# A change to a kernel

A Trainium2 kernel in Tile. Each change is traced through the code before it is run; then its result is given, and at the end why.

## The kernel

This version passes the check below. Lines that stand in the diff are not repeated here, as marked.

~~~python
# ... lines 1 to 3 stand in the diff
import concourse.tile as tile
from concourse import mybir
from concourse._compat import with_exitstack
from concourse.masks import make_identity
F32 = mybir.dt.float32
AF = mybir.ActivationFunctionType
ALU = mybir.AluOpType
AX = mybir.AxisListType
P = 128
S = 1024
NT = S // P
DQ = 512
NQ = DQ // P
DC = 384
NC_ = DC // P
H = 16
HD0 = 64
INNER = H * HD0
# ... lines 22 to 45 stand in the diff
    for i, n in enumerate(("gamma", "beta", "norm_w")):
        nc.scalar.dma_start(cols[:, i, :], a[n])
    bo = const.tile([P, DQ], F32, name="bo")
    nc.scalar.dma_start(bo, a["bo"].partition_broadcast(P))
    cos = const.tile([P, NT, HD1], F32, name="cos")
# ... lines 51 to 234 stand in the diff
            nc.vector.tensor_mul(heads(t1), heads(pp), spread(c_))
            nc.vector.tensor_mul(heads(t2)[:, :, :, :hd], heads(pp)[:, :, :, hd:], spread(s_[:, :, :hd]))
# ... lines 237 to 243 stand in the diff
            nc.gpsimd.tensor_scalar_max(sm, ss, EPS_L2 * EPS_L2)
            ri = sb.tile([P, nh], F32, tag="ri", bufs=2, name=f"{name}_r{t0}")
            rsqrt(ri, sm)
            nc.gpsimd.tensor_mul(
                t2.rearrange("p (h d) -> p h d", d=HD1),
# ... lines 249 to 254 stand in the diff
                    nc.tensor.transpose(
                        pt[:, (g * TH + i) * P : (g * TH + i + 1) * P],
# ... lines 257 to 342 stand in the diff
    emb = np.concatenate([freqs, freqs], axis=-1)
    cos, sin = np.cos(emb).astype(np.float32), np.sin(emb).astype(np.float32)
    sin[:, : HD1 // 2] *= -1
    return [np.ascontiguousarray(v.reshape(NT, P, HD1).transpose(1, 0, 2)) for v in (cos, sin)]
def kernel(**inputs):
    import concourse.bacc as bacc
    from concourse.bass_utils import run_bass_kernel_spmd as run
    def by_feature(v):
        return np.ascontiguousarray(np.asarray(v).reshape(NQ, P).T)
    L0, L1 = "L0_xattn_", "L1_xattn_"
    given = {n: np.ascontiguousarray(inputs[n]) for n in ("x", "ctx_768")}
    given |= {n: np.ascontiguousarray(inputs[L0 + n]) for n in ("Wq", "Wk", "Wv", "Wo", "bo")}
    given |= {n: by_feature(inputs[L0 + n]) for n in ("gamma", "beta")}
    given |= {n: np.ascontiguousarray(inputs[L1 + n]) for n in ("wq", "wkv", "wout")}
    given["norm_w"] = by_feature(inputs[L1 + "norm_w"])
    given["cos"], given["sin"] = _rope_tables()
    nc = bacc.Bacc("TRN2", target_bir_lowering=False, num_devices=1)
    arrays = {f"in_{n}_dram": v for n, v in given.items()}
    aps = {n: nc.dram_tensor(f"in_{n}_dram", v.shape, F32, kind="ExternalInput").ap() for n, v in given.items()}
    out = nc.dram_tensor("out_0_dram", given["x"].shape, F32, kind="ExternalOutput").ap()
    with tile.TileContext(nc) as tc:
        xattn_kernel(tc, aps, out)
    r = run(nc, [arrays], core_ids=[0])
    return r.results[0]["out_0_dram"]
~~~

## The check

Each version is built for the chip and then run in the instruction-level simulator with its race detector on. The run must end, and the outputs must be finite and agree with the reference within bounds. A version can fail by a data race, a semaphore race, a deadlock, NaN or inf, wrong values, a read of memory that it has not written, or a refusal by the build. The simulator fills memory that was never written with NaN and refuses most reads of bytes that still belong to an earlier tile. Tile gives a tile its slot at its first write; tiles of one tag take their slots in the order in which the code first writes them, while other ready work may be reordered; a deadlock over slots is found when the kernel is built.

## Change 1, to the kernel above

~~~diff
--- before.py
+++ after.py
@@ -1,3 +1,4 @@
+from collections import deque
 from contextlib import ExitStack
 import numpy as np
 import concourse.bass as bass
@@ -22,24 +23,53 @@
 NPAIR = INNER // P
 HD1 = 32
 NGRP = DQ // P
+FH = DQ // 2
 EPS = 1e-5
 EPS_L2 = 1e-12
+class Units:
+    def __init__(self):
+        self.todo = deque()
+        self.owed = 0.0
+    def add(self, units):
+        self.todo.extend(units)
+    def total(self):
+        return sum(c for c, _ in self.todo)
+    def fill(self, us):
+        self.owed += us
+        while self.todo and self.owed > 0:
+            c, f = self.todo.popleft()
+            f()
+            self.owed -= c
+        if not self.todo:
+            self.owed = min(self.owed, 0.0)
+    def drain(self):
+        while self.todo:
+            self.todo.popleft()[1]()
+        self.owed = 0.0
 @with_exitstack
 def xattn_kernel(ctx: ExitStack, tc: tile.TileContext, a: dict, out: bass.AP):
     nc = tc.nc
     x, c = a["x"], a["ctx_768"]
     B = x.shape[0]
     const = ctx.enter_context(tc.tile_pool(name="const", bufs=1))
-    wts = ctx.enter_context(tc.tile_pool(name="wts", bufs=1))
     sb = ctx.enter_context(tc.tile_pool(name="sb", bufs=2))
     ps_s = ctx.enter_context(tc.tile_pool(name="ps_s", bufs=2, space=bass.MemoryType.PSUM))
-    ps_1 = ctx.enter_context(tc.tile_pool(name="ps_1", bufs=4, space=bass.MemoryType.PSUM))
+    ps_t = ctx.enter_context(tc.tile_pool(name="ps_t", bufs=2, space=bass.MemoryType.PSUM))
+    ps_f = ctx.enter_context(tc.tile_pool(name="ps_f", bufs=2, space=bass.MemoryType.PSUM))
+    ctx.enter_context(tc.manual_schedule())
     def bank(name):
-        return ps_1.tile([P, 512], F32, tag="bank", name=name)
+        return ps_f.tile([P, 512], F32, tag="f", name=name)
+    def tbank(name):
+        return ps_t.tile([P, 512], F32, tag="t", name=name)
+    turn = [0]
+    def evac(dst, src):
+        turn[0] ^= 1
+        if turn[0]:
+            nc.scalar.copy(dst, src)
+        else:
+            nc.vector.tensor_copy(dst, src)
     ident = const.tile([P, P], F32, name="ident")
     make_identity(nc, ident)
-    ones = const.tile([P, HD0], F32, name="ones")
-    nc.gpsimd.memset(ones, 1.0)
     nhalf = const.tile([P, 16], F32, name="nhalf")
     nc.gpsimd.memset(nhalf, -0.5)
     cols = const.tile([P, 3, NQ], F32, name="cols")
@@ -51,184 +81,286 @@
     nc.scalar.dma_start(cos, a["cos"])
     sin = const.tile([P, NT, HD1], F32, name="sin")
     nc.scalar.dma_start(sin, a["sin"])
-    wkv = wts.tile([P, NC_, 2 * DQ], F32, name="wkv")
-    wq1 = wts.tile([P, NQ, DQ], F32, name="wq1")
-    wo0 = wts.tile([P, NPAIR, DQ], F32, name="wo0")
-    wo1 = wts.tile([P, NGRP, DQ], F32, name="wo1")
-    def load_resident():
-        nc.scalar.dma_start(wo0, a["Wo"].rearrange("(n p) m -> p n m", p=P))
-        nc.scalar.dma_start(wkv, a["wkv"].rearrange("(n p) m -> p n m", p=P))
-        nc.scalar.dma_start(wq1, a["wq"].rearrange("(n p) m -> p n m", p=P))
-        nc.scalar.dma_start(wo1, a["wout"].rearrange("(n p) m -> p n m", p=P))
     def rsqrt(o, v):
         nc.gpsimd.tensor_tensor(o, v, nhalf[:, : v.shape[1]], ALU.pow)
-    def project_T(dst, w, src, nk, name):
-        for h in range(2):
-            pp = bank(f"{name}_{h}")
-            for k in range(nk):
-                nc.tensor.matmul(pp, w[:, k, :], src[h][:, k, :], start=k == 0, stop=k == nk - 1)
-            nc.any.tensor_copy(dst[:, h * 512 : (h + 1) * 512], pp)
-    def add_projection(xt, lhs, w, t, n, name):
-        pp = bank(name)
-        for i in range(n):
-            nc.tensor.matmul(pp, lhs[i][:, t * P : (t + 1) * P], w[:, i, :], start=i == 0, stop=i == n - 1)
-        nc.vector.tensor_add(xt, xt, pp)
-    def load_batch(b):
-        xt = []
-        ct = []
-        for h in range(2):
+    def context_units(b, ct):
+        raws = {}
+        def load(h):
             for t in range(4 * h, 4 * h + 4):
-                xt.append(sb.tile([P, DQ], F32, tag="x", bufs=8, name=f"x_{b}_{t}"))
-                nc.sync.dma_start(xt[t], x[b, t * P : (t + 1) * P, :])
-            raw = sb.tile([P, 4, DC], F32, tag="wide", bufs=3, name=f"c_{b}_{h}")
-            nc.sync.dma_start(raw, c[b, h * 512 : (h + 1) * 512, :].rearrange("(t p) d -> p t d", p=P))
-            cT = sb.tile([P, NC_, 512], F32, tag="ctxT", bufs=2, name=f"cT_{b}_{h}")
-            for k in range(NC_):
-                pp = bank(f"ptc_{b}_{h}_{k}")
-                for t in range(4):
-                    nc.tensor.transpose(pp[:, t * P : (t + 1) * P], raw[:, t, k * P : (k + 1) * P], ident)
-                nc.any.tensor_copy(cT[:, k, :], pp)
-            ct.append(cT)
-        return xt, ct
-    def norm_T(xt, b, layer):
+                raws[t] = sb.tile([P, DC], F32, tag="row", bufs=5, name=f"c_{b}_{t}")
+                nc.sync.dma_start(raws[t], c[b, t * P : (t + 1) * P, :])
+        def turn_over(h, k):
+            if k == 0:
+                ct.append(sb.tile([P, NC_, 512], F32, tag="ctxT", bufs=2, name=f"cT_{b}_{h}"))
+            pp = bank(f"ptc_{b}_{h}_{k}")
+            for t in range(4):
+                nc.tensor.transpose(pp[:, t * P : (t + 1) * P], raws[4 * h + t][:, k * P : (k + 1) * P], ident)
+            evac(ct[h][:, k, :], pp)
         res = []
         for h in range(2):
-            xh = sb.tile([P, 4, DQ], F32, tag="wide", bufs=3, name=f"xh{layer}_{b}_{h}")
+            res.append((0.0, lambda h=h: load(h)))
+            res += [(0.45, lambda h=h, k=k: turn_over(h, k)) for k in range(NC_)]
+        return res
+    def norm_units(b, layer, hT, rows):
+        got = {}
+        def stats(h):
+            src = rows(h)
             rs = sb.tile([P, 4], F32, tag="rs", bufs=2, name=f"rs{layer}_{b}_{h}")
+            xn = []
             if layer == 0:
                 mv = sb.tile([P, 4, 2], F32, tag="mv", bufs=2, name=f"mv_{b}_{h}")
                 for t in range(4):
                     st = sb.tile([P, 6], F32, tag="st", bufs=2, name=f"st_{b}_{h}_{t}")
-                    nc.vector.bn_stats(st, xt[4 * h + t])
+                    nc.vector.bn_stats(st, src[t])
                     nc.vector.bn_aggr(mv[:, t, :], st)
                 ve = sb.tile([P, 4], F32, tag="ve", bufs=2, name=f"ve_{b}_{h}")
                 nc.gpsimd.tensor_scalar(ve, mv[:, :, 1], 1.0, EPS, ALU.mult, ALU.add)
                 rsqrt(rs, ve)
                 for t in range(4):
                     nc.vector.tensor_scalar(
-                        xh[:, t, :], xt[4 * h + t], mv[:, t, 0:1], rs[:, t : t + 1], ALU.subtract, ALU.mult
+                        src[t], src[t], mv[:, t, 0:1], rs[:, t : t + 1], ALU.subtract, ALU.mult
                     )
-                    nc.gpsimd.tensor_add(xt[4 * h + t], xt[4 * h + t], bo)
+                xn = src
             else:
                 ss = sb.tile([P, 4], F32, tag="ve", bufs=2, name=f"ss_{b}_{h}")
                 for t in range(4):
-                    nc.scalar.activation(xh[:, t, :], xt[4 * h + t], AF.Square, accum_out=ss[:, t : t + 1])
+                    xn.append(sb.tile([P, DQ], F32, tag="row", bufs=5, name=f"xn_{b}_{h}_{t}"))
+                    nc.scalar.activation(xn[t], src[t], AF.Square, accum_out=ss[:, t : t + 1])
                 ms = sb.tile([P, 4], F32, tag="ms", bufs=2, name=f"ms_{b}_{h}")
                 nc.gpsimd.tensor_scalar(ms, ss, 1.0 / DQ, EPS, ALU.mult, ALU.add)
                 rsqrt(rs, ms)
                 for t in range(4):
-                    nc.vector.tensor_scalar_mul(xh[:, t, :], xt[4 * h + t], rs[:, t : t + 1])
-            hT = sb.tile([P, NQ, 512], F32, tag="hT", bufs=2, name=f"hT{layer}_{b}_{h}")
-            for k in range(NQ):
-                pp = bank(f"pth{layer}_{b}_{h}_{k}")
-                for t in range(4):
-                    nc.tensor.transpose(pp[:, t * P : (t + 1) * P], xh[:, t, k * P : (k + 1) * P], ident)
-                if layer == 0:
-                    nc.scalar.activation(
-                        hT[:, k, :], pp, AF.Identity, bias=cols[:, 1, k : k + 1], scale=cols[:, 0, k : k + 1]
-                    )
-                else:
-                    nc.vector.tensor_scalar_mul(hT[:, k, :], pp, cols[:, 2, k : k + 1])
-            res.append(hT)
-        return res
-    def load_pair_weights(b, p):
+                    nc.vector.tensor_scalar_mul(xn[t], src[t], rs[:, t : t + 1])
+            got[h] = xn
+        def turn_over(h, k):
+            if k == 0:
+                hT.append(sb.tile([P, NQ, 512], F32, tag="hT", bufs=2, name=f"hT{layer}_{b}_{h}"))
+            pp = bank(f"pth{layer}_{b}_{h}_{k}")
+            for t in range(4):
+                nc.tensor.transpose(pp[:, t * P : (t + 1) * P], got[h][t][:, k * P : (k + 1) * P], ident)
+            if layer == 0:
+                nc.scalar.activation(
+                    hT[h][:, k, :], pp, AF.Identity, bias=cols[:, 1, k : k + 1], scale=cols[:, 0, k : k + 1]
+                )
+            else:
+                nc.vector.tensor_scalar_mul(hT[h][:, k, :], pp, cols[:, 2, k : k + 1])
+        return [
+            [(0.0, lambda h=h: stats(h))] + [(0.45, lambda h=h, k=k: turn_over(h, k)) for k in range(NQ)]
+            for h in range(2)
+        ]
+    def load_rows(b):
+        def rows(h):
+            res = []
+            for t in range(4 * h, 4 * h + 4):
+                r = sb.tile([P, DQ], F32, tag="row", bufs=5, name=f"xr_{b}_{t}")
+                nc.sync.dma_start(r, x[b, t * P : (t + 1) * P, :])
+                res.append(r)
+            return res
+        return rows
+    def load_x(b, xt):
+        for t in range(NT):
+            xt.append(sb.tile([P, DQ], F32, tag="x", bufs=8, name=f"x_{b}_{t}"))
+            nc.sync.dma_start(xt[t], x[b, t * P : (t + 1) * P, :])
+            nc.gpsimd.tensor_add(xt[t], xt[t], bo)
+    def add_units(xt, lhs, w, name, cs, then=None):
+        n = len(cs)
+        def one(t, i, pp=[None]):
+            if i == 0:
+                pp[0] = bank(f"{name}_{t}")
+            nc.tensor.matmul(
+                pp[0], lhs(cs[i])[:, t * P : (t + 1) * P], w(cs[i]), start=i == 0, stop=i == n - 1
+            )
+            if i == n - 1:
+                nc.vector.tensor_add(xt[t], xt[t], pp[0])
+                if then is not None:
+                    then(t)
+        return [[(0.86, lambda t=t, i=i: one(t, i)) for i in range(n)] for t in range(NT)]
+    def pair_load(b, p):
         w = sb.tile([P, NQ + 2 * NC_, P], F32, tag="wpair", bufs=2, name=f"w_{b}_{p}")
         f = slice(p * P, (p + 1) * P)
         nc.sync.dma_start(w[:, :NQ, :], a["Wq"][:, f].rearrange("(n p) m -> p n m", p=P))
         nc.sync.dma_start(w[:, NQ : NQ + NC_, :], a["Wk"][:, f].rearrange("(n p) m -> p n m", p=P))
         nc.sync.dma_start(w[:, NQ + NC_ :, :], a["Wv"][:, f].rearrange("(n p) m -> p n m", p=P))
         return w
-    QB = 256
-    def pair0(b, p, hT, ct):
-        w = load_pair_weights(b, p)
+    def pair_units(b, p, w, hT, ct, res):
         n = f"{b}_{p}"
-        kT = sb.tile([P, S], F32, tag="qk", bufs=5, name=f"kT0_{n}")
-        project_T(kT, w[:, NQ : NQ + NC_, :], ct, NC_, f"pk0_{n}")
-        v = sb.tile([P, NT, P], F32, tag="v", bufs=2, name=f"v0_{n}")
-        for h in range(2):
-            pp = bank(f"pv0_{n}_{h}")
-            for t in range(4):
-                for k in range(NC_):
+        def project(what, src, w0, nk, h, k, st={}):
+            if h == 0 and k == 0:
+                res[what] = sb.tile([P, S], F32, tag="qk", bufs=6, name=f"{what}0_{n}")
+            if k == 0:
+                st["pp"] = bank(f"p{what}0_{n}_{h}")
+            nc.tensor.matmul(st["pp"], w[:, w0 + k, :], src[h][:, k, :], start=k == 0, stop=k == nk - 1)
+            if k == nk - 1:
+                evac(res[what][:, h * 512 : (h + 1) * 512], st["pp"])
+        def values(h, t, st={}):
+            if h == 0 and t == 0:
+                res["v"] = sb.tile([P, NT, P], F32, tag="v", bufs=2, name=f"v0_{n}")
+            if t == 0:
+                st["pp"] = bank(f"pv0_{n}_{h}")
+            for k in range(NC_):
+                nc.tensor.matmul(
+                    st["pp"][:, t * P : (t + 1) * P],
+                    ct[h][:, k, t * P : (t + 1) * P],
+                    w[:, NQ + NC_ + k, :],
+                    start=k == 0,
+                    stop=k == NC_ - 1,
+                )
+            if t == 3:
+                evac(res["v"][:, 4 * h : 4 * h + 4, :].rearrange("p t f -> p (t f)"), st["pp"])
+        return (
+            [(0.86, lambda h=h, k=k: project("kT", ct, NQ, NC_, h, k)) for h in range(2) for k in range(NC_)]
+            + [(0.86, lambda h=h, k=k: project("qT", hT, 0, NQ, h, k)) for h in range(2) for k in range(NQ)]
+            + [(0.66, lambda h=h, t=t: values(h, t)) for h in range(2) for t in range(4)]
+        )
+    BQ = 2
+    r = [slice(j * HD0, (j + 1) * HD0) for j in range(2)]
+    class Attention0:
+        def __init__(self, b, units):
+            self.b, self.u = b, units
+            self.turned = None
+            self.blocks = deque()
+            self.e, self.rb, self.eT = {}, {}, {}
+        def scores(self, p, i, pr):
+            n = f"{self.b}_{p}_{i}"
+            sc = [ps_s.tile([P, S], F32, tag="s", name=f"s0_{n}_{j}") for j in range(2)]
+            for kb in range(2):
+                for j in range(2):
                     nc.tensor.matmul(
-                        pp[:, t * P : (t + 1) * P],
-                        ct[h][:, k, t * P : (t + 1) * P],
-                        w[:, NQ + NC_ + k, :],
-                        start=k == 0,
-                        stop=k == NC_ - 1,
+                        sc[j][:, kb * 512 : (kb + 1) * 512],
+                        pr["qT"][r[j], i * P : (i + 1) * P],
+                        pr["kT"][r[j], kb * 512 : (kb + 1) * 512],
+                        start=True,
+                        stop=True,
                     )
-            nc.any.tensor_copy(v[:, 4 * h : 4 * h + 4, :].rearrange("p t f -> p (t f)"), pp)
-        qT = sb.tile([P, S], F32, tag="qk", bufs=5, name=f"qT0_{n}")
-        project_T(qT, w[:, :NQ, :], hT, NQ, f"pq0_{n}")
-        vals = sb.tile([P, S], F32, tag="vals", bufs=5, name=f"vals0_{n}")
-        for qb in range(S // QB):
-            eT = [sb.tile([P, NT, QB], F32, tag="wide", bufs=3, name=f"eT_{n}_{qb}_{j}") for j in range(2)]
-            rT = bank(f"rT_{n}_{qb}")
-            for i in range(QB // P):
-                q0 = qb * QB + i * P
-                rb = sb.tile([P, P], F32, tag="rb", bufs=2, name=f"rb_{n}_{qb}_{i}")
-                sc = []
-                for j in range(2):
-                    sc.append(ps_s.tile([P, S], F32, tag="s", name=f"s0_{n}_{qb}_{i}_{j}"))
-                r = [slice(j * HD0, (j + 1) * HD0) for j in range(2)]
-                for kb in range(2):
-                    for j in range(2):
-                        nc.tensor.matmul(
-                            sc[j][:, kb * 512 : (kb + 1) * 512],
-                            qT[r[j], q0 : q0 + P],
-                            kT[r[j], kb * 512 : (kb + 1) * 512],
-                            start=True,
-                            stop=True,
-                        )
-                for j in range(2):
-                    m = sb.tile([P, 1], F32, tag="m", bufs=4, name=f"m_{n}_{qb}_{i}_{j}")
-                    nc.vector.tensor_reduce(m, sc[j], AX.X, ALU.max, negate=True)
-                    e = sb.tile([P, S], F32, tag="e", bufs=3, name=f"e0_{n}_{qb}_{i}_{j}")
-                    l = sb.tile([P, 1], F32, tag="l", bufs=4, name=f"l_{n}_{qb}_{i}_{j}")
-                    nc.scalar.activation(e, sc[j], AF.Exp, bias=m, accum_out=l)
-                    li = sb.tile([P, 1], F32, tag="li", bufs=4, name=f"li_{n}_{qb}_{i}_{j}")
-                    nc.vector.reciprocal(li, l)
-                    nc.gpsimd.tensor_scalar(rb[:, r[j]], ones, li, HD0**-0.5, ALU.mult, ALU.mult)
-                    for g in range(2):
-                        pp = bank(f"pe_{n}_{qb}_{i}_{j}_{g}")
-                        for k in range(4):
-                            nc.tensor.transpose(
-                                pp[:, k * P : (k + 1) * P], e[:, (4 * g + k) * P : (4 * g + k + 1) * P], ident
-                            )
-                        to = eT[j][:, 4 * g : 4 * g + 4, i * P : (i + 1) * P]
-                        of = pp.rearrange("p (k q) -> p k q", q=P)
-                        if g == 0:
-                            nc.vector.tensor_copy(to, of)
-                        else:
-                            nc.scalar.copy(to, of)
-                nc.tensor.transpose(rT[:, i * P : (i + 1) * P], rb, ident)
-            rs = sb.tile([P, QB], F32, tag="rTs", bufs=2, name=f"rTs_{n}_{qb}")
-            nc.scalar.copy(rs, rT[:, :QB])
-            av = bank(f"av_{n}_{qb}")
+            return sc
+        def step(self, p, i, pr, us):
+            n = f"{self.b}_{p}_{i}"
+            sc = self.scores(p, i, pr)
+            m = sb.tile([P, 2], F32, tag="m", bufs=3, name=f"m_{n}")
+            l = sb.tile([P, 2], F32, tag="l", bufs=3, name=f"l_{n}")
+            li = sb.tile([P, 2], F32, tag="li", bufs=3, name=f"li_{n}")
+            e = [sb.tile([P, S], F32, tag="e", bufs=4, name=f"e0_{n}_{j}") for j in range(2)]
+            def top(j):
+                nc.vector.tensor_reduce(m[:, j : j + 1], sc[j], AX.X, ALU.max, negate=True)
+            def exp(j):
+                nc.scalar.activation(e[j], sc[j], AF.Exp, bias=m[:, j : j + 1], accum_out=l[:, j : j + 1])
+            top(0)
+            self.turn_over(0, 0)
+            self.turn_over(0, 1)
+            exp(0)
+            top(1)
+            self.u.fill(us * 0.4)
+            self.turn_over(1, 0)
+            exp(1)
+            self.u.fill(us * 0.4)
+            self.turn_over(1, 1)
+            self.turned_over()
+            self.u.fill(us * 0.2)
+            if len(self.blocks) > 1:
+                self.product()
+            nc.vector.reciprocal(li, l)
+            rb = sb.tile([P, P], F32, tag="rb", bufs=4, name=f"rb_{n}")
+            nc.gpsimd.tensor_scalar(
+                rb.rearrange("p (j d) -> p j d", j=2),
+                li.unsqueeze(2).to_broadcast([P, 2, HD0]),
+                HD0**-0.5,
+                0.0,
+                ALU.mult,
+                ALU.add,
+            )
+            self.turned = (p, i, pr, e, rb)
+        def turn_over(self, j, g):
+            if self.turned is None:
+                return
+            p, i, pr, e, rb = self.turned
+            key = (p, i // BQ)
+            if (j, g) == (0, 0) and i % BQ == 0:
+                self.eT[key] = [
+                    sb.tile([P, NT, BQ * P], F32, tag="big", bufs=4, name=f"eT_{self.b}_{p}_{i}_{jj}")
+                    for jj in range(2)
+                ]
+                self.rb[key] = []
+            if (j, g) == (0, 0):
+                self.rb[key].append(rb)
+            pp = tbank(f"pe_{self.b}_{p}_{i}_{j}_{g}")
+            for k in range(4):
+                nc.tensor.transpose(
+                    pp[:, k * P : (k + 1) * P], e[j][:, (4 * g + k) * P : (4 * g + k + 1) * P], ident
+                )
+            i0 = i % BQ
+            to = self.eT[key][j][:, 4 * g : 4 * g + 4, i0 * P : (i0 + 1) * P]
+            of = pp.rearrange("p (k q) -> p k q", q=P)
+            if g == 0:
+                nc.scalar.copy(to, of)
+            else:
+                nc.vector.tensor_copy(to, of)
+        def turned_over(self):
+            if self.turned is not None:
+                p, i, pr, _, _ = self.turned
+                if i % BQ == BQ - 1:
+                    self.blocks.append((p, i // BQ, pr))
+                self.turned = None
+        def product(self):
+            p, q, pr = self.blocks.popleft()
+            n = f"{self.b}_{p}_{q}"
+            eT = self.eT.pop((p, q))
+            W = BQ * P
+            rT = tbank(f"rT_{n}")
+            for k, rb in enumerate(self.rb.pop((p, q))):
+                nc.tensor.transpose(rT[:, k * P : (k + 1) * P], rb, ident)
+            rs = sb.tile([P, W], F32, tag="rTs", bufs=2, name=f"rTs_{n}")
+            nc.scalar.copy(rs, rT[:, :W])
+            av = bank(f"av_{n}")
             for k in range(NT):
                 for j in range(2):
-                    nc.tensor.matmul(av[r[j], :QB], v[:, k, r[j]], eT[j][:, k, :], start=k == 0, stop=k == NT - 1)
-            nc.vector.tensor_mul(vals[:, qb * QB : (qb + 1) * QB], av[:, :QB], rs)
-        return vals
+                    nc.tensor.matmul(
+                        av[r[j], :W], pr["v"][:, k, r[j]], eT[j][:, k, :], start=k == 0, stop=k == NT - 1
+                    )
+            if q == 0:
+                pr["vals"] = sb.tile([P, S], F32, tag="vals", bufs=6, name=f"vals0_{self.b}_{p}")
+            nc.vector.tensor_mul(pr["vals"][:, q * W : (q + 1) * W], av[:, :W], rs)
+        def finish(self):
+            for j in range(2):
+                for g in range(2):
+                    self.turn_over(j, g)
+                    self.u.fill(0.9)
+            self.turned_over()
+            while self.blocks:
+                self.u.fill(1.8)
+                self.product()
     TH = 2
-    FH = DQ // 2
-    def rotated_T(dst, src, nk, w, half, name):
-        for t0 in range(0, NT, TH):
-            pp = bank(f"{name}_p{t0}")
-            for i in range(TH):
-                t = t0 + i
-                for k in range(nk):
-                    nc.tensor.matmul(
-                        pp[:, i * FH : (i + 1) * FH],
-                        src[t // 4][:, k, (t % 4) * P : (t % 4 + 1) * P],
-                        w[:, k, half * FH : (half + 1) * FH],
-                        start=k == 0,
-                        stop=k == nk - 1,
-                    )
-            hd = HD1 // 2
-            def heads(ap):
-                return ap.rearrange("p (t h d) -> p t h d", t=TH, d=HD1)
-            def spread(ap):
-                return ap.unsqueeze(2).to_broadcast([P, TH, FH // HD1, ap.shape[2]])
+    def half_load(half):
+        f0, f1 = half * FH, (half + 1) * FH
+        wk = sb.tile([P, NC_, 2, FH], F32, tag="wkv", bufs=1, name=f"wkv_{half}")
+        for i in range(2):
+            nc.sync.dma_start(
+                wk[:, :, i, :], a["wkv"][:, i * DQ + f0 : i * DQ + f1].rearrange("(n p) m -> p n m", p=P)
+            )
+        wq = sb.tile([P, NQ, FH], F32, tag="wq1", bufs=1, name=f"wq1_{half}")
+        nc.sync.dma_start(wq, a["wq"][:, f0:f1].rearrange("(n p) m -> p n m", p=P))
+        return wk, wq
+    def rotated_units(dst, src, nk, w, name):
+        hd, nh = HD1 // 2, TH * FH // HD1
+        tiles = {}
+        def heads(ap):
+            return ap.rearrange("p (t h d) -> p t h d", t=TH, d=HD1)
+        def spread(ap):
+            return ap.unsqueeze(2).to_broadcast([P, TH, FH // HD1, ap.shape[2]])
+        def project(t0, i):
+            if i == 0:
+                tiles[t0] = [bank(f"{name}_p{t0}")]
+            pp = tiles[t0][0]
+            t = t0 + i
+            for k in range(nk):
+                nc.tensor.matmul(
+                    pp[:, i * FH : (i + 1) * FH],
+                    src[t // 4][:, k, (t % 4) * P : (t % 4 + 1) * P],
+                    w(k),
+                    start=k == 0,
+                    stop=k == nk - 1,
+                )
+            if i < TH - 1:
+                return
             c_, s_ = cos[:, t0 : t0 + TH, :], sin[:, t0 : t0 + TH, :]
             t1 = sb.tile([P, TH * FH], F32, tag="t1", bufs=2, name=f"{name}_a{t0}")
             t2 = sb.tile([P, TH * FH], F32, tag="t2", bufs=2, name=f"{name}_b{t0}")
@@ -237,7 +369,9 @@
             nc.vector.tensor_mul(heads(t2)[:, :, :, hd:], heads(pp)[:, :, :, :hd], spread(s_[:, :, hd:]))
             nc.gpsimd.tensor_add(t1, t1, t2)
             nc.gpsimd.tensor_mul(t2, t1, t1)
-            nh = TH * FH // HD1
+            tiles[t0] = [t1, t2]
+        def lengths(t0):
+            t1, t2 = tiles[t0]
             ss = sb.tile([P, nh], F32, tag="ss", bufs=2, name=f"{name}_s{t0}")
             nc.vector.tensor_reduce(ss, t2.rearrange("p (h d) -> p h d", d=HD1), AX.X, ALU.add)
             sm = sb.tile([P, nh], F32, tag="sm", bufs=2, name=f"{name}_m{t0}")
@@ -249,6 +383,10 @@
                 t1.rearrange("p (h d) -> p h d", d=HD1),
                 ri.unsqueeze(2).to_broadcast([P, nh, HD1]),
             )
+        def turn_over(t0):
+            if t0 == 0:
+                dst.extend(sb.tile([P, S], F32, tag="qk", bufs=6, name=f"{name}_{g}") for g in range(2))
+            t2 = tiles.pop(t0)[1]
             pt = bank(f"{name}_t{t0}")
             for g in range(2):
                 for i in range(TH):
@@ -257,86 +395,229 @@
                         t2[:, i * FH + g * P : i * FH + (g + 1) * P],
                         ident,
                     )
+            nc.scalar.copy(dst[0][:, t0 * P : (t0 + TH) * P], pt[:, : TH * P])
+            nc.vector.tensor_copy(dst[1][:, t0 * P : (t0 + TH) * P], pt[:, TH * P :])
+        cost = 0.44 * nk
+        res = []
+        for t0 in range(0, NT + TH, TH):
+            if t0 < NT:
+                res.append((cost, lambda t0=t0: project(t0, 0)))
+            if t0 > 0:
+                res.append((0.0, lambda t0=t0: lengths(t0 - TH)))
+            if t0 < NT:
+                res.append((cost, lambda t0=t0: project(t0, 1)))
+            if t0 > 0:
+                res.append((0.45, lambda t0=t0: turn_over(t0 - TH)))
+        return res
+    def value_units(b, half, wk, ct, v):
+        def one(t0, i, st={}):
+            if t0 == 0 and i == 0:
+                for g in range(2):
+                    v.append(
+                        sb.tile([P, NT, 4, 2, HD1], F32, tag="big", bufs=4, name=f"v1_{b}_{half}_{g}")
+                    )
+                    nc.gpsimd.memset(v[g][:, :, :, 1, :], 1.0)
+            if i == 0:
+                st["pp"] = bank(f"pv1_{b}_{half}_{t0}")
+            t = t0 + i
+            for k in range(NC_):
+                nc.tensor.matmul(
+                    st["pp"][:, i * FH : (i + 1) * FH],
+                    ct[t // 4][:, k, (t % 4) * P : (t % 4 + 1) * P],
+                    wk[:, k, 1, :],
+                    start=k == 0,
+                    stop=k == NC_ - 1,
+                )
+            if i == TH - 1:
+                pv = st["pp"].rearrange("p (t g h d) -> p g t h d", t=TH, g=2, d=HD1)
+                nc.scalar.copy(v[0][:, t0 : t0 + TH, :, 0, :], pv[:, 0])
+                nc.vector.tensor_copy(v[1][:, t0 : t0 + TH, :, 0, :], pv[:, 1])
+        return [(1.3, lambda t0=t0, i=i: one(t0, i)) for t0 in range(0, NT, TH) for i in range(TH)]
+    class Attention1:
+        def __init__(self, b, units):
+            self.b, self.u = b, units
+            self.last = None
+            self.av = None
+        def step(self, half, g, qb, k, kT, qT, v, res, us):
+            n = f"{self.b}_{half}_{g}_{qb}_{k}"
+            sc = [ps_s.tile([P, 2, 512], F32, tag="s", name=f"s1_{n}_{u}") for u in range(2)]
+            for j in range(4):
+                rr = slice(j * HD1, (j + 1) * HD1)
+                nc.tensor.matmul(
+                    sc[j // 2][:, j % 2, :],
+                    kT[g][rr, k * P : (k + 1) * P],
+                    qT[g][rr, qb * 512 : (qb + 1) * 512],
+                    start=True,
+                    stop=True,
+                )
+            es = []
+            for u in range(2):
+                e = sb.tile([P, 2, 512], F32, tag="e", bufs=4, name=f"e1_{n}_{u}")
+                nc.scalar.activation(e, sc[u], AF.Exp, scale=float(np.sqrt(np.float32(HD1))))
+                es.append(e)
+            self.product()
+            self.u.fill(us)
+            self.last = (half, g, qb, k, v, es, res)
+        def product(self):
+            if self.last is None:
+                return
+            half, g, qb, k, v, es, res = self.last
+            n = f"{self.b}_{half}_{g}_{qb}"
+            if k == 0:
+                self.av = [tbank(f"av1_{n}_{u}") for u in range(2)]
+            for j in range(4):
+                u, rr = j // 2, slice(j % 2 * 2 * HD1, (j % 2 + 1) * 2 * HD1)
+                nc.tensor.matmul(
+                    self.av[u][rr, :],
+                    v[g][:, k, j].rearrange("p c d -> p (c d)"),
+                    es[u][:, j % 2, :],
+                    start=k == 0,
+                    stop=k == NT - 1,
+                )
+            if k == NT - 1:
+                self.divide(half, g, qb, res)
+            self.last = None
+        def divide(self, half, g, qb, res):
+            n = f"{self.b}_{half}_{g}_{qb}"
+            if qb == 0:
+                res.append(sb.tile([P, S], F32, tag="vals", bufs=6, name=f"o1_{self.b}_{half}_{g}"))
+            o = res[-1]
+            got = []
+            for u in range(2):
+                s = sb.tile([P, 512], F32, tag=f"t{u + 1}", bufs=2, name=f"avs_{n}_{u}")
+                if u == 0:
+                    nc.vector.tensor_copy(s, self.av[u])
+                else:
+                    nc.scalar.copy(s, self.av[u])
+                got.append(s)
+            rc = [sb.tile([P, 512], F32, tag="rc", bufs=2, name=f"rc_{n}_{u}") for u in range(2)]
+            for j in range(4):
+                u, r0 = j // 2, j % 2 * 2 * HD1
+                nc.vector.reciprocal(rc[u][r0 : r0 + HD1], got[u][r0 + HD1 : r0 + 2 * HD1])
+            for j in range(4):
+                u, r0 = j // 2, j % 2 * 2 * HD1
+                nc.gpsimd.tensor_mul(
+                    o[j * HD1 : (j + 1) * HD1, qb * 512 : (qb + 1) * 512],
+                    got[u][r0 : r0 + HD1],
+                    rc[u][r0 : r0 + HD1],
+                )
+    def wo_load(src, i, name):
+        w = sb.tile([P, 2, DQ], F32, tag="wo", bufs=2, name=name)
+        nc.sync.dma_start(w, src[i * 2 * P : (i + 1) * 2 * P, :].rearrange("(n p) m -> p n m", p=P))
+        return w
+    def flat(lists):
+        return [u for lst in lists for u in lst]
+    def prepare_units(b):
+        st = {"ct": [], "hT": [], "pairs": [{} for _ in range(NPAIR)]}
+        def load():
+            st["w"] = pair_load(b, 0)
+        def first():
+            return pair_units(b, 0, st["w"], st["hT"], st["ct"], st["pairs"][0])
+        norms = norm_units(b, 0, st["hT"], load_rows(b))
+        units = [(0.0, load)] + context_units(b, st["ct"]) + flat(norms)
+        return st, units, first
+    work = Units()
+    st, units, first = prepare_units(0)
+    work.add(units)
+    work.drain()
+    work.add(first())
+    work.drain()
+    tail = []
+    for b in range(B):
+        ct, hT, pairs = st["ct"], st["hT"], st["pairs"]
+        xt = []
+        att = Attention0(b, work)
+        w = {}
+        wo = {}
+        for p in range(NPAIR):
+            if p + 1 < NPAIR:
+                w[p + 1] = pair_load(b, p + 1)
+                proj = pair_units(b, p + 1, w[p + 1], hT, ct, pairs[p + 1])
+            else:
+                proj = []
+                wk, wq = half_load(0)
+                kT = []
+                proj = rotated_units(kT, ct, NC_, lambda k, wk=wk: wk[:, k, 0, :], f"k1_{b}_0")
+            other = []
+            if p < 2:
+                other = tail[p * len(tail) // 2 : (p + 1) * len(tail) // 2]
+            elif p % 2 == 0:
+                if p == 2:
+                    load_x(b, xt)
+                i = p // 2 - 1
+                wo[i] = wo_load(a["Wo"], i, f"wo0_{b}_{i}")
+                outs = add_units(
+                    xt,
+                    lambda n: pairs[n]["vals"],
+                    lambda n, i=i: wo[i][:, n % 2, :],
+                    f"po0_{b}_{i}",
+                    (p - 2, p - 1),
+                )
+                other = flat(outs[:4])
+            else:
+                other = flat(outs[4:])
+            work.add(proj[: len(proj) // 3])
+            work.add(other)
+            work.add(proj[len(proj) // 3 :])
+            for i in range(NT):
+                att.step(p, i, pairs[p], work.total() / (NT - i))
+            work.drain()
+        wo[3] = wo_load(a["Wo"], 3, f"wo0_{b}_3")
+        wo1 = [wo_load(a["wout"], i, f"wo1_{b}_{i}") for i in range(2)]
+        outs = add_units(
+            xt, lambda n: pairs[n]["vals"], lambda n: wo[3][:, n % 2, :], f"po0_{b}_3", (6, 7)
+        )
+        att.finish()
+        xnT = []
+        norms = norm_units(b, 1, xnT, lambda h: xt[4 * h : 4 * h + 4])
+        v, qT = [], []
+        values = value_units(b, 0, wk, ct, v)
+        work.add(flat(outs[:4]))
+        work.add(norms[0][:1])
+        work.add(flat(outs[4:]))
+        work.add(norms[1][:1] + norms[0][1:])
+        work.add(values[:4])
+        work.add(norms[1][1:])
+        work.add(rotated_units(qT, xnT, NQ, lambda k: wq[:, k, :], f"q1_{b}_0"))
+        work.add(values[4:])
+        work.drain()
+        att1 = Attention1(b, work)
+        o = []
+        first = None
+        for half in range(2):
+            if half == 0:
+                wk1, wq1 = half_load(1)
+                kT1, qT1, v1 = [], [], []
+                work.add(rotated_units(kT1, ct, NC_, lambda k: wk1[:, k, 0, :], f"k1_{b}_1"))
+                work.add(value_units(b, 1, wk1, ct, v1))
+                work.add(rotated_units(qT1, xnT, NQ, lambda k: wq1[:, k, :], f"q1_{b}_1"))
+            elif b + 1 < B:
+                st, units, first = prepare_units(b + 1)
+                work.add(units)
+            n = 0
             for g in range(2):
-                nc.any.tensor_copy(dst[g][:, t0 * P : (t0 + TH) * P], pt[:, g * TH * P : (g + 1) * TH * P])
-    def half1(b, half, ct, xnT):
-        n = f"{b}_{half}"
-        kT = [sb.tile([P, S], F32, tag="qk", bufs=5, name=f"kT1_{n}_{g}") for g in range(2)]
-        rotated_T(kT, ct, NC_, wkv, half, f"k1_{n}")
-        v = [sb.tile([P, NT, 4, 2, HD1], F32, tag="v", bufs=2, name=f"v1_{n}_{g}") for g in range(2)]
-        for g in range(2):
-            nc.gpsimd.memset(v[g][:, :, :, 1, :], 1.0)
-        for t0 in range(0, NT, TH):
-            pp = bank(f"pv1_{n}_{t0}")
-            for i in range(TH):
-                t = t0 + i
-                for k in range(NC_):
-                    nc.tensor.matmul(
-                        pp[:, i * FH : (i + 1) * FH],
-                        ct[t // 4][:, k, (t % 4) * P : (t % 4 + 1) * P],
-                        wkv[:, k, DQ + half * FH : DQ + (half + 1) * FH],
-                        start=k == 0,
-                        stop=k == NC_ - 1,
-                    )
-            for g in range(2):
-                nc.any.tensor_copy(
-                    v[g][:, t0 : t0 + TH, :, 0, :],
-                    pp.rearrange("p (t g h d) -> p g t h d", t=TH, g=2, d=HD1)[:, g],
-                )
-        qT = [sb.tile([P, S], F32, tag="qk", bufs=5, name=f"qT1_{n}_{g}") for g in range(2)]
-        rotated_T(qT, xnT, NQ, wq1, half, f"q1_{n}")
-        res = []
-        for g in range(2):
-            o = sb.tile([P, S], F32, tag="vals", bufs=5, name=f"o1_{n}_{g}")
-            for qb in range(2):
-                q = slice(qb * 512, (qb + 1) * 512)
-                av = [bank(f"av1_{n}_{g}_{qb}_{u}") for u in range(2)]
-                for k in range(NT):
-                    es = []
-                    sc = [ps_s.tile([P, 2, 512], F32, tag="s", name=f"s1_{n}_{g}_{qb}_{k}_{u}") for u in range(2)]
-                    for j in range(4):
-                        r = slice(j * HD1, (j + 1) * HD1)
-                        nc.tensor.matmul(
-                            sc[j // 2][:, j % 2, :],
-                            kT[g][r, k * P : (k + 1) * P],
-                            qT[g][r, q],
-                            start=True,
-                            stop=True,
-                        )
-                    for u in range(2):
-                        e = sb.tile([P, 2, 512], F32, tag="e", bufs=3, name=f"e1_{n}_{g}_{qb}_{k}_{u}")
-                        nc.scalar.activation(e, sc[u], AF.Exp, scale=float(np.sqrt(np.float32(HD1))))
-                        es.append(e)
-                    for j in range(4):
-                        u, r = j // 2, slice(j % 2 * 2 * HD1, (j % 2 + 1) * 2 * HD1)
-                        nc.tensor.matmul(
-                            av[u][r, :],
-                            v[g][:, k, j].rearrange("p c d -> p (c d)"),
-                            es[u][:, j % 2, :],
-                            start=k == 0,
-                            stop=k == NT - 1,
-                        )
-                for j in range(4):
-                    u, r0 = j // 2, j % 2 * 2 * HD1
-                    rc = sb.tile([P, 512], F32, tag="t1", bufs=2, name=f"rc_{n}_{g}_{qb}_{j}")
-                    nc.vector.reciprocal(rc[r0 : r0 + HD1], av[u][r0 + HD1 : r0 + 2 * HD1, :])
-                    nc.vector.tensor_mul(o[j * HD1 : (j + 1) * HD1, q], av[u][r0 : r0 + HD1, :], rc[r0 : r0 + HD1])
-            res.append(o)
-        return res
-    for b in range(B):
-        xt, ct = load_batch(b)
-        hT = norm_T(xt, b, 0)
-        for h in range(2):
-            vals = [pair0(b, p, hT, ct) for p in range(4 * h, 4 * h + 4)]
-            if b == 0 and h == 0:
-                load_resident()
-            for t in range(NT):
-                add_projection(xt[t], vals, wo0[:, 4 * h : 4 * h + 4, :], t, 4, f"po0_{b}_{h}_{t}")
-        xnT = norm_T(xt, b, 1)
-        o = half1(b, 0, ct, xnT) + half1(b, 1, ct, xnT)
-        for t in range(NT):
-            add_projection(xt[t], o, wo1, t, NGRP, f"po1_{b}_{t}")
-            nc.sync.dma_start(out[b, t * P : (t + 1) * P, :], xt[t])
+                for qb in range(2):
+                    for k in range(NT):
+                        if n == 8 and first is not None:
+                            work.drain()
+                            work.add(first())
+                        att1.step(half, g, qb, k, kT, qT, v, o, work.total() / (32 - n))
+                        n += 1
+            work.drain()
+            kT, qT, v = kT1, qT1, v1
+        att1.product()
+        tail = flat(
+            add_units(
+                xt,
+                lambda n, o=o: o[n],
+                lambda n, wo1=wo1: wo1[n // 2][:, n % 2, :],
+                f"po1_{b}",
+                (0, 1, 2, 3),
+                then=lambda t, b=b, xt=xt: nc.sync.dma_start(out[b, t * P : (t + 1) * P, :], xt[t]),
+            )
+        )
+    work.add(tail)
+    work.drain()
 def _rope_tables():
     inv_freq = 1.0 / 10000.0 ** (np.arange(0, HD1, 2, dtype=np.float32) / HD1)
     freqs = np.einsum("i,j->ij", np.arange(S, dtype=np.float32), inv_freq)
~~~

### Trace

1. Hunks in order.
- Imports: `deque`.
- `Units` (queued closures with costs), `FH` moved, pool `wts` gone, PSUM pools now `ps_s` 2, `ps_t` 2, `ps_f` 2, and `tc.manual_schedule()` entered. `bank` uses tag "f", `tbank` tag "t"; `evac` alternates ScalarE and VectorE; `ones` removed.
- `context_units`, `norm_units`, `load_rows` use tag "row", bufs=5. `load_x` issues its loads and adds at once; `add_units`, `pair_units` are split into units.
- `Attention0`: tags "e" 4, "big" 4, "rb" 4, "vals" 6, lagged transposes and products.
- `half_load` ("wkv" 1, "wq1" 1), `rotated_units`, `value_units`, `Attention1`, `wo_load` ("wo" 2).
- Driver: `prepare_units`, the pair loop, the layer-1 preparation, the half loop, `tail`.

2. PSUM space: "s" is 4 KiB × 2 = 4 banks, "t" 2, "f" 2; in all 8 of 8. It fits exactly.

3. SBUF space is near the limit, so in bytes. row 5·2048=10240, ctxT 12288, hT 16384, x 16384, wpair 10240, qk 24576, v 8192, e 16384, big 32768, vals 24576, rTs 2048, wkv 6144, wq1 4096, wo 8192, t1 and t2 8192, rc 4096, rb 2048: 206848. Constants: 512+64+64+2048+1024+1024=4736. Small tiles padded to 32 bytes: rs, mv, st, ve, ms 320; m, l, li 288; ss, sm, ri 384; together 992. The sum is 212576 against about 212,800. It fits with about 250 bytes over.

4. Scores and exps in `Attention0.step`. Does "e" overflow? Two `e` tiles of the previous step are held by `self.turned`, and two are new; the first new write is `exp(0)`. Four slots hold four. "s": the next step's matmuls follow both exps in the code. Closed by bufs=4 and by the order in `step`.

5. Blocks. Block q is appended at step 2q+2 and multiplied at step 2q+4. "big" for q+2 is first written at step 2q+5, so two blocks of two tiles are live: 4 of 4. "rb" for steps 2q to 2q+3 is live when `product()` reads, and the new `rb` is written after it: 4 of 4.

6. "vals". At batch b≥1, four `o` tiles live through p=0 and 1, plus pairs 0 and 1: 6. Vals 2 comes at p=2 after `work.drain()` has emitted the tail. Are vals of pair 1 read before being written? At p=2 the first outs read columns 0:512, blocks (1,0) and (1,1), which were done in p=1; `outs[4:]` come at p=3, after (1,3) was multiplied at p=2, i=2. Closed.

7. "qk" in the half loop. kT, qT of half 0 are 4 tiles, kT1 makes 6. qT1 needs the g=0 pair freed, after step n=15. Costs: k1 12.36, values 10.4, q1 15.88, total 38.64, about 1.21 per step; q1 begins around n=18. Closed.

8. Operands. `rb` is built on GpSimd from SBUF `li`; `divide` copies PSUM to `s` before GpSimd reads it, so rule 3 of the Trainium skill's PSUM page (GpSimd cannot touch PSUM) is kept. The two `av` halves occupy partitions 0-63 and 64-127, separate quadrants, so their `start` clears stay apart.

9. Bank "f" with units left half done. `work.add(proj[: len(proj) // 3])` takes 22//3 = 7 of the pair units: 6 for kT and the first qT matmul (h=0, k=0), whose bank stays held while `other` runs. An out-projection holds a second bank between its own units. `product` then asks for `av = bank(...)`. Do three coincide? At p=2: total 24.2. After step 0, 4 units are popped; after step 1, 7; after step 2, 11, i.e. 4 outs, an even number, so no out bank is open at `product`. After step 4, 18 units: outs finished. No clash at p=2.

10. The same with `tail` at p=1 of batch 1, if B exceeds 1: 16 units of four matmuls per tile; total 31.08. Popped after steps 0, 1, 2: 5, 9, 14. At step 2, 14−7 = 7 tail units, so t=5 of the tail is open after three of four matmuls, and qT is open. `len(self.blocks) > 1` holds ((0,3) and (1,0)), so `av` wants a third "f" slot. The units that close the held banks come later on TensorE. In written order this is a cycle. B comes from the input and is not printed.

11. An earlier place: the layer-1 norm, batch 0. Order in the queue: `norms[0][:1]` (stats(0)), `flat(outs[4:])`, then `work.add(norms[1][:1] + norms[0][1:])`, thus stats(1) before turn_over(0, 0..3). stats(0) writes `xn_0_0_0` to `xn_0_0_3` with tag "row": 4 slots. stats(1) wants four more: `xn_0_1_0` takes the fifth, and `xn_0_1_1` needs a slot still held by half 0.

12. When is half 0 released? Its last readers are `nc.tensor.transpose(... got[h][t] ...)` for k=0..3, all written after stats(1). Could they nevertheless run while the Square of `xn_0_1_1` waits on ScalarE? TensorE is free to do k=0 and k=1 in the two "f" banks. k=2 needs a bank released by `nc.vector.tensor_scalar_mul(hT[h][:, k, :], pp, ...)`. On VectorE that instruction stands behind stats(1)'s `nc.vector.tensor_scalar_mul(xn[t], src[t], rs[...])`, which needs `rs`, made from `ss`, which needs all four Squares. The Trainium skill's PSUM page gives the ScalarE and VectorE queues as strict FIFO.

13. The cycle: Square `xn_0_1_1` ← release of a half-0 row ← transposes k=2, 3 ← bank ← VectorE evacuation k=0 ← stats(1) multiplies ← Square `xn_0_1_1`. It stands if the written order is the engine order, which the name `tc.manual_schedule()` indicates; its body is not printed. If ready work were still moved forward, the transposes and evacuations could go first and the cycle would vanish.

14. "wo" at the end of a batch: `wo[3]`, then `wo1[0]`, `wo1[1]` with bufs=2. The third load needs `wo[3]` released, whose readers are later in the code. On the engines only the sync queue waits, and the outs need nothing later from it. This alone need not hang under per-engine order, though a strictly sequential slot assignment would refuse it, and it comes even before step 11's place.

15. Remaining: "wkv" 1 is reloaded after values of half 0 drained; "x" 8 is reloaded at p=2 after the tail; context rows load(1) comes after the turn_overs of half 0. All close.

16. Weighing: space, operands and values close. Three slot demands rely on later code to release them: "wo", "row" at layer 1, and "f" in a later batch. The "row" one closes a cycle through ScalarE, VectorE and TensorE in the very first batch, independent of timing under the written order. The forecast is a slot deadlock found at build; the doubt is whether the manual schedule still permits reordering.

Verdict before the run: it deadlocks (chance of passing: 21 in 100).

### Result

The version deadlocked.

~~~text
DeadlockException: Deadlock detected!
Tile xn_0_1_1_4507 (needed by I-4508, InstActivation from kernel.py::128) is waiting for a slot of tag 'row' of pool 'sb' (bufs=5); all of that tag's slots are held by xn_0_0_0_4472, xn_0_0_1_4474, xn_0_0_2_4476, xn_0_0_3_4478, xn_0_1_0_4505.
Tile pth1_0_0_2_4533 (needed by I-4534, InstMatmult from kernel.py::140) is waiting for a slot of tag 'f' of pool 'ps_f' (bufs=2); all of that tag's slots are held by pth1_0_0_0_4521, pth1_0_0_1_4527.
Tile wkv_1_4732 (needed by I-4733, InstDMACopy from kernel.py::336) is waiting for a slot of tag 'wkv' of pool 'sb' (bufs=1); all of that tag's slots are held by wkv_0_3806.
If the tiles on a line above must be live at the same time, raise bufs= for their tag or give some of them another tag.
  line 644, in kernel: with tile.TileContext(nc) as tc:
~~~

## Trying a fix

Steps 11 to 13 found it: xn_0_1_1 lacks a row slot, and pth1_0_0_2 an f bank. wkv_1 waits only for later value units. Steps 9 and 10 give the av slip. Likewise at step 24 avs_1 finds both t2 slots awaiting turn_over.

~~~diff
--- before.py
+++ after.py
@@ -401,12 +401,12 @@
         res = []
         for t0 in range(0, NT + TH, TH):
+            if t0 > 0:
+                res.append((0.0, lambda t0=t0: lengths(t0 - TH)))
             if t0 < NT:
                 res.append((cost, lambda t0=t0: project(t0, 0)))
             if t0 > 0:
-                res.append((0.0, lambda t0=t0: lengths(t0 - TH)))
+                res.append((0.45, lambda t0=t0: turn_over(t0 - TH)))
             if t0 < NT:
                 res.append((cost, lambda t0=t0: project(t0, 1)))
-            if t0 > 0:
-                res.append((0.45, lambda t0=t0: turn_over(t0 - TH)))
         return res
     def value_units(b, half, wk, ct, v):
@@ -557,7 +557,7 @@
             else:
                 other = flat(outs[4:])
-            work.add(proj[: len(proj) // 3])
+            work.add(proj[: 2 * NC_])
             work.add(other)
-            work.add(proj[len(proj) // 3 :])
+            work.add(proj[2 * NC_ :])
             for i in range(NT):
                 att.step(p, i, pairs[p], work.total() / (NT - i))
@@ -576,5 +576,5 @@
         work.add(norms[0][:1])
         work.add(flat(outs[4:]))
-        work.add(norms[1][:1] + norms[0][1:])
+        work.add(norms[0][1:] + norms[1][:1])
         work.add(values[:4])
         work.add(norms[1][1:])
~~~

Half 0 is transposed before stats(1) claims rows. Cutting after 2 * NC_ = 6 units leaves no projection bank open across other, so av has one. turn_over before project(t0, 1) leaves one t2 live at divide; it briefly needs both f banks, one open and one free. No space is added. Later slot demands and never-run values in the second layer remain the risk. Chance of passing: 83 in 100.

The patched version passed the check.

The run confirms that this build orders without a deadlock and its outputs agree; the patched version was not run on a chip. The last hunk, which puts `norms[0][1:]` before `norms[1][:1]`, cures the reported cycle. It gives up the queueing of half 1's statistics before half 0's transposes. The hunks for "f" and "t2" were not tested alone, so neither fault is proven by a run. The `wo1[1]` load could also move behind the units that read `wo[3]`.

## Why change 1 failed

The rule: under a written order, a tile's first write must not hold back, through the in-order engines, work that its slot's release needs. The buffer counts and queue order come from the code, strict FIFO on ScalarE and VectorE from the Trainium skill's PSUM page.

Before the change, `norm_T` wrote each half's transposes before the next half's statistics, and no manual schedule was entered.

The same rule covers the two faults that no run showed. A bank opened by the `qT` projection must close before two more "f" tiles are wanted at once. In `divide`, a "t2" tile must not wait for a `turn_over` that is written after the next `av` pair.

On a chip. The build stops while the instructions are being ordered, so no program exists and nothing reaches a chip.

The trace in hindsight. The forecast was right. Steps 11 to 13 decided it and hold.

Steps 12 and 13 rested on what `tc.manual_schedule()` does, whose body is not printed. The result settles that the written order was not rearranged to escape the cycle. It also fits step 14's doubt about "wo": no "wo" wait is listed, and the patched version keeps those three loads in place.

Step 10's fault needs a second batch, and the build stopped on the cycle in the first, so no run shows it. The patched version closes it by cutting `proj` after a whole group. The trace did not follow "t2" through `divide` in the half loop. There two rotated tiles can be live when `avs` asks for a third slot, so step 16's count of three slot demands that rely on later code is one short.

To carry over. When work is split into units and requeued under a written-order schedule, count the tiles of each tag live between a producer unit and its last reader unit. Where another producer of that tag is queued between them, or may fall between them by cost, follow the wait through the in-order engines to see whether the release lies behind it.
